# A change to a kernel

A Trainium2 kernel in raw Bass. Each change is traced through the code before it is run; then its result is given, and at the end why.

## The inputs

From the reference program:

~~~python
kernel_name = 'mk_macaron_d1_jaxref_r8_aafb87'
_drawn_inputs = setup_inputs
def setup_inputs(seed: int=0):
    np.random.seed(seed)
    _w = jnp.asarray
    def _L0_attn_setup():
        import jax, jax.numpy as jnp
        import numpy as np
        B, T, V = (4, 512, 128)
        DECAY_INIT = 3.0
        key = jax.random.key(seed)
        k_x, = jax.random.split(key, 1)
        x = jax.random.normal(k_x, (B, T, V), dtype=jnp.float32)
        return {'x': x, 'decay_logit': jnp.asarray(DECAY_INIT, dtype=jnp.float32), 'out_scale': jnp.asarray(0.1, dtype=jnp.float32), 'q_scale': jnp.ones((V,), dtype=jnp.float32), 'k_scale': jnp.ones((V,), dtype=jnp.float32)}
    _L0_attn_in = _L0_attn_setup()
    def _L0_ffn_setup():
        import jax, jax.numpy as jnp
        import numpy as np
        B, S, H, D, E = (4, 128, 128, 512, 8)
        key = jax.random.key(seed)
        ks = jax.random.split(key, 12)
        def init(k, shape, fan_in):
            return jax.random.normal(k, shape, jnp.float32) / np.float32(np.sqrt(fan_in))
        return {'x': jax.random.normal(ks[0], (B, S, H), jnp.float32), 'Wq': init(ks[1], (H, H), H), 'bq': jnp.zeros((H,), jnp.float32), 'Wk': init(ks[2], (H, H), H), 'bk': jnp.zeros((H,), jnp.float32), 'Wv': init(ks[3], (H, H), H), 'bv': jnp.zeros((H,), jnp.float32), 'Wo': init(ks[4], (H, H), H), 'bo': jnp.zeros((H,), jnp.float32), 'Wg': init(ks[5], (H, E), H), 'bg': jnp.zeros((E,), jnp.float32), 'W1': init(ks[6], (E, H, D), H), 'b1': jnp.zeros((E, D), jnp.float32), 'W2': init(ks[7], (E, D, H), D), 'b2': jnp.zeros((E, H), jnp.float32)}
    _L0_ffn_in = _L0_ffn_setup()
    _d = {'L0_attn_x': _L0_attn_in['x'], 'L0_attn_decay_logit': _L0_attn_in['decay_logit'], 'L0_attn_out_scale': _L0_attn_in['out_scale'], 'L0_attn_q_scale': _L0_attn_in['q_scale'], 'L0_attn_k_scale': _L0_attn_in['k_scale'], 'L0_ffn_Wq': _L0_ffn_in['Wq'], 'L0_ffn_bq': _L0_ffn_in['bq'], 'L0_ffn_Wk': _L0_ffn_in['Wk'], 'L0_ffn_bk': _L0_ffn_in['bk'], 'L0_ffn_Wv': _L0_ffn_in['Wv'], 'L0_ffn_bv': _L0_ffn_in['bv'], 'L0_ffn_Wo': _L0_ffn_in['Wo'], 'L0_ffn_bo': _L0_ffn_in['bo'], 'L0_ffn_Wg': _L0_ffn_in['Wg'], 'L0_ffn_bg': _L0_ffn_in['bg'], 'L0_ffn_W1': _L0_ffn_in['W1'], 'L0_ffn_b1': _L0_ffn_in['b1'], 'L0_ffn_W2': _L0_ffn_in['W2'], 'L0_ffn_b2': _L0_ffn_in['b2']}
    _x0 = _d['L0_attn_x']
    _d['L0_attn_x'] = jax.random.normal(jax.random.fold_in(jax.random.key(seed), 1), (8, 256, 128), dtype=_x0.dtype)
    del _x0
    return _d
def setup_inputs(seed=0):
    import zlib
    import numpy as np
    out = dict(_drawn_inputs(seed))
    spreads = {'L0_attn_q_scale': (1.0, 0.2),
     'L0_attn_k_scale': (1.0, 0.2),
     'L0_ffn_bq': (0.0, 0.8),
     'L0_ffn_bk': (0.0, 0.8),
     'L0_ffn_bv': (0.0, 0.1),
     'L0_ffn_bo': (0.0, 0.1),
     'L0_ffn_bg': (0.0, 0.779),
     'L0_ffn_b1': (0.0, 0.406),
     'L0_ffn_b2': (0.0, 0.278)}
    factors = {}
    for name, (base, spread) in spreads.items():
        noise = np.random.default_rng([zlib.crc32(name.encode()), seed]).standard_normal(out[name].shape)
        drawn = base * np.exp(spread * noise) if base else spread * noise
        out[name] = jnp.asarray(drawn.astype(out[name].dtype))
    for name, factor in factors.items():
        out[name] = (out[name] * factor).astype(out[name].dtype)
    return out
~~~

## The kernel

This version passes the check below. Parts that the changes do not touch are left out, as marked.

~~~python
from contextlib import ExitStack
import concourse.bass as bass
from concourse import mybir
F32 = mybir.dt.float32
F32R = mybir.dt.float32r
ALU = mybir.AluOpType
ACT = mybir.ActivationFunctionType
AX_X = mybir.AxisListType.X
P = 128
NCH = 4
CH = 512
TL = CH // P
SEQ = 256
NB = CH // SEQ
NE = 8
DQ = 4
UNITS = NE * DQ
PHASES = 2 * NCH
EPS = 1e-5
LAG = 3
NU = 2
# ... lines 22 to 30 stand in the diff
AT_AT = (13, 15)
AT_C, AT_A, AT_LG, AT_GT = 17, 19, 22, 26
AT_FOLD = 7
AT_RNORM = 8
AT_VT = 12
# ... lines 36 to 43 stand in the diff
            return ctx.enter_context(nc.sbuf_tensor(name, shape, dt))
        def bank(name):
            return ctx.enter_context(nc.psum_tensor(name, [P, 512], F32))
# ... lines 47 to 75 stand in the diff
        v = sb("v", [P, TL, P])
        st_p = sb("st_p", [P, TL, 6])
        mv_p = sb("mv_p", [P, TL, 2])
        rs_p = sb("rs_p", [P, 2, TL])
        st_r = sb("st_r", [P, TL, 6])
        mv_r = sb("mv_r", [P, TL, 2])
        rs_r = sb("rs_r", [P, 2, TL])
        uT = sb("uT", [P, CH])
        qT = sb("qT", [P, CH])
        kT = sb("kT", [P, CH])
# ... lines 86 to 90 left out
        attn = sb("attn", [P, NB, 2, SEQ])
        attnT = sb("attnT", [P, NB, 2, SEQ])
        cT = sb("cT", [P, CH])
        facc = sb("facc", [P, 2, CH])
        zhi = sb("zhi", [P, 2, CH], F32R)
        zlo = sb("zlo", [P, 2, CH], F32R)
        lg = sb("lg", [P, TL, NE])
        lmx = sb("lmx", [P, TL])
        lsh = sb("lsh", [P, TL, NE])
        lex = sb("lex", [P, TL, NE])
        lsm = sb("lsm", [P, TL])
        lrc = sb("lrc", [P, TL])
        gts = sb("gts", [P, TL, NE])
        gT = sb("gT", [NE, CH])
        gbc = sb("gbc", [P, 2, NE, CH])
        hF = sb("hF", [P, NHF, CH])
        hhi = sb("hhi", [P, NHS, CH], F32R)
        hlo = sb("hlo", [P, NHS, CH], F32R)
        gated = sb("gated", [P, 2, CH])
        rqT = sb("rqT", [P, CH])
        rkT = sb("rkT", [P, CH])
        pT = sb("pT", [P, NB, 384])
        up_ps = [bank(f"up_ps{i}") for i in range(NU)]
# ... lines 114 to 132 stand in the diff
        up_ready, relu_done = sem("up_ready"), sem("relu_done")
        hi_act_done, hi_vec_done, lo_done = sem("hi_act_done"), sem("hi_vec_done"), sem("lo_done")
        down_ready, gate_done, sum_done = sem("down_ready"), sem("gate_done"), sem("sum_done")
        p_stat, p_var, p_eps, p_rstd, p_u = (sem(f"p_{n}") for n in ("stat", "var", "eps", "rstd", "u"))
        r_stat, r_var, r_eps, r_rstd, r_v = (sem(f"r_{n}") for n in ("stat", "var", "eps", "rstd", "v"))
        uT_ready, uT_done = sem("uT_ready"), sem("uT_done")
        q_ready, q_done = sem("q_ready"), sem("q_done")
        k_ready, k_done = sem("k_ready"), sem("k_done")
        sc_ready, smx_done, nmx_done = sem("sc_ready"), sem("smx_done"), sem("nmx_done")
        exp_done, rsum_done, attn_done = sem("exp_done"), sem("rsum_done"), sem("attn_done")
        at_ready, at_done = sem("at_ready"), sem("at_done")
        c_ready, c_done = sem("c_ready"), sem("c_done")
        a_ready, z_done, zhi_done, zlo_done = sem("a_ready"), sem("z_done"), sem("zhi_done"), sem("zlo_done")
        lg_ready, lg_done, lmx_done, lsh_done = sem("lg_ready"), sem("lg_done"), sem("lmx_done"), sem("lsh_done")
        lex_done, lsm_done, lrc_done, gts_done = sem("lex_done"), sem("lsm_done"), sem("lrc_done"), sem("gts_done")
        gT_ready, gT_done = sem("gT_ready"), sem("gT_done")
        gates_out = sem("gates_out")
        gbc_in = [sem(f"gbc_in{i}") for i in range(2)]
        fold_ready, fold_done = sem("fold_ready"), sem("fold_done")
        vT_ready, rqk_done = sem("vT_ready"), sem("rqk_done")
        rsc_ready, pT_done = sem("rsc_ready"), sem("pT_done")
        r_ready, rx_done = sem("r_ready"), sem("rx_done")
        stored = sem("stored")
        per_phase = {True: HI_ON_ACT.count(True), False: HI_ON_ACT.count(False)}
        def hi_count(j, n, on_act):
            return per_phase[on_act] * j + HI_ON_ACT[:n + 1].count(on_act)
        def rows_of(chunk):
            return xs[:, bass.ds(chunk * TL, TL), :] if not isinstance(chunk, int) else \
                xs[:, chunk * TL:(chunk + 1) * TL, :]
# ... lines 162 to 185 stand in the diff
                if k >= 2:
                    sp.wait_ge(gbc_in[par], 16 * (k // 2))
                sp.dma_start(gates_dram[par], gT[:, :]).then_inc(gates_out, 16)
                sp.wait_ge(gates_out, 16 * (k + 1))
                if k >= 2:
                    sp.wait_ge(gate_done, NE * (k - 1))
                sp.dma_start(gbc[:, par, :, :], gates_dram[par:par + 1].to_broadcast([P, NE, CH])
                             ).then_inc(gbc_in[par], 16)
# ... lines 194 to 202 stand in the diff
            for j in range(PHASES):
                if j > NCH:
                    store(j - 1)
                if j + 1 < PHASES:
                    spread_gates(j + 1)
            store(PHASES - 1)
            sp.wait_ge(stored, 16 * NCH)
        @block.tensor
        def _(pe):
            def up(j, n):
# ... lines 213 to 219 stand in the diff
                    pe.wait_ge(relu_done, T - NU + 1)
# ... lines 221 to 228 stand in the diff
                if j == 0 and d == 0:
                    pe.wait_ge(wlo_done, 2 * e + 2)
# ... lines 231 to 243 stand in the diff
                    last = pe.transpose(dst[:, t * P:(t + 1) * P], src_of(t), ident)
                last.then_inc(done, 1)
            def p_uT(k):
                pe.wait_ge(p_u, k + 1)
                if k >= 1:
                    pe.wait_ge(gT_done, k)
# ... lines 250 to 259 stand in the diff
                keys = kT[:, b * SEQ:(b + 1) * SEQ]
                for i in range(2):
                    last = pe.matmul(p_ps[1 - b][:, i * SEQ:(i + 1) * SEQ],
                                     qT[:, b * SEQ + i * P:b * SEQ + (i + 1) * P], keys, start=True, stop=True)
                last.then_inc(sc_ready, 1)
            def p_attnT(k, b):
                pe.wait_ge(attn_done, NB * k + b + 1)
                for kt in range(2):
                    for i in range(2):
                        at = kt * SEQ + i * P
                        last = pe.transpose(p_ps[1 - b][:, at:at + P], attn[:, b, i, kt * P:(kt + 1) * P], ident)
                last.then_inc(at_ready, 1)
            def p_context(k):
                pe.wait_ge(at_done, NB * (k + 1))
                for b in range(NB):
                    for kt in range(2):
                        last = pe.matmul(p_ps[1][:, b * SEQ:(b + 1) * SEQ], u[:, 2 * b + kt, :],
                                         attnT[:, b, kt, :], start=(kt == 0), stop=(kt == 1))
                last.then_inc(c_ready, 1)
            def p_project(k):
                pe.wait_ge(c_done, k + 1)
                if k == 0:
                    pe.wait_ge(wvo_done, 1)
                pe.matmul(p_ps[0][:, :], wvo[:, :], cT[:, :], start=True, stop=True).then_inc(a_ready, 1)
            def p_logits(k):
# ... lines 285 to 291 stand in the diff
                for t in range(TL):
                    last = pe.transpose(p_ps[0][0:NE, t * P:(t + 1) * P], gts[:, t, :], ident)
                last.then_inc(gT_ready, 1)
            def fold(j):
                pe.wait_ge(sum_done, NE * (j + 1))
                if 1 <= j <= NCH:
                    pe.wait_ge(rx_done, j)
                elif j > NCH:
                    pe.wait_ge(fold_done, j)
                transpose_tiles(r_ps[0], lambda t: facc[:, j % 2, t * P:(t + 1) * P], fold_ready)
            def r_vT(c):
                pe.wait_ge(r_v, c + 1)
                transpose_tiles(r_ps[1], lambda t: v[:, t, :], vT_ready)
            def r_scores(c, b):
                pe.wait_ge(rqk_done, c + 1)
                o = b * SEQ
                pe.matmul(r_ps[b][:, 0:P], rkT[:, o:o + P], rqT[:, o:o + P], start=True, stop=True)
                pe.matmul(r_ps[b][:, P:P + SEQ], rkT[:, o + P:o + SEQ], rqT[:, o:o + SEQ],
                          start=True, stop=True).then_inc(rsc_ready, 1)
            def r_retrieve(c):
                pe.wait_ge(pT_done, NB * (c + 1))
                for b in range(NB):
                    t0 = r_ps[0][:, (2 * b) * P:(2 * b + 1) * P]
                    t1 = r_ps[0][:, (2 * b + 1) * P:(2 * b + 2) * P]
                    pe.matmul(t0, pT[:, b, 0:P], v[:, 2 * b, :], start=True, stop=False)
# ... lines 317 to 334 stand in the diff
            for b in range(NB):
# ... lines 336 to 344 stand in the diff
                    up(j, n)
                    if n >= LAG:
# ... lines 347 to 352 stand in the diff
                        if j <= NCH:
                            if n == AT_VT:
                                r_vT(j - 1)
                            if n in AT_RSC:
                                r_scores(j - 1, AT_RSC.index(n))
                            if n == AT_R:
                                r_retrieve(j - 1)
                    k = j + 1
                    if k < PHASES:
# ... lines 362 to 374 left out
                            p_project(k)
                        if n == AT_LG:
                            p_logits(k)
                        if n == AT_GT:
                            p_gatesT(k)
            for n in range(UNITS - LAG, UNITS):
                down(PHASES - 1, n)
# ... lines 382 to 414 stand in the diff
                    act.wait_ge(z_done, k)
# ... lines 416 to 426 stand in the diff
                if k >= 1:
                    act.wait_ge(attn_done, NB * (k - 1) + b + 1)
                for i in range(2):
                    last = act.activation(ex[:, b, i, :], p_ps[1 - b][:, i * SEQ:(i + 1) * SEQ], ACT.Exp,
                                          bias=nmx[:, b, i:i + 1], scale=SCALE, accum_out=esum[:, b, i:i + 1])
                last.then_inc(exp_done, 1)
            def p_attnT(k, b):
                act.wait_ge(at_ready, NB * k + b + 1)
                act.copy(attnT[:, b, :, :].rearrange("p a s -> p (a s)"), p_ps[1 - b][:, :]).then_inc(at_done, 1)
            def p_context(k):
                act.wait_ge(c_ready, k + 1)
                act.copy(cT[:, :], p_ps[1][:, :]).then_inc(c_done, 1)
            def p_gate_exp(k):
                act.wait_ge(lsh_done, k + 1)
                act.activation(lex[:, :, :], lsh[:, :, :], ACT.Exp).then_inc(lex_done, 1)
            def p_gatesT(k):
                act.wait_ge(gT_ready, k + 1)
                if k >= 1:
                    act.wait_ge(gates_out, 16 * k)
# ... lines 446 to 460 stand in the diff
            act.copy(wvo[:, :], down_ps[0][:, 0:P]).then_inc(wvo_done, 1)
            for b in range(NB):
                p_exp(0, b)
            for b in range(NB):
                p_attnT(0, b)
# ... lines 466 to 478 stand in the diff
                        if n == 24:
                            act.wait_ge(dcy_vec, 2)
                            act.activation(dcy[:, 3:4], dcy[:, 2:3], ACT.Exp, scale=-1.0).then_inc(dcy_act, 1)
                            act.wait_ge(dcy_act, 1)
# ... lines 483 to 489 stand in the diff
                    if k < PHASES:
                        if n == AT_UT:
                            p_uT(k)
                        if n == AT_Q:
                            p_q(k)
                        if n == AT_K:
                            p_k(k)
# ... lines 497 to 502 left out
                        if n == AT_LG:
                            p_gate_exp(k)
                        if n == AT_GT:
                            p_gatesT(k)
        @block.vector
        def _(dve):
            def hi(j, n):
                T = UNITS * j + n
                if T >= NHS:
                    dve.wait_ge(down_ready, T - NHS + 1)
                dve.wait_ge(relu_done, T + 1)
                dve.tensor_copy(hhi[:, T % NHS, :], hF[:, T % NHF, :]).then_inc(hi_vec_done, 1)
            def lo(j, n):
# ... lines 516 to 521 stand in the diff
            def gate(j, e):
                G = NE * j + e
                dve.wait_ge(down_ready, UNITS * j + DQ * (e + 1))
                if e == 0:
                    dve.wait_ge(gbc_in[j % 2], 16 * (j // 2 + 1))
# ... lines 527 to 533 stand in the diff
                    last = dve.bn_stats(st[:, t, :], row_tile(chunk, t))
                last.then_inc(stat, 1)
                dve.wait_ge(stat, count)
                for t in range(TL):
                    last = dve.bn_aggr(mv[:, t, :], st[:, t, :])
                last.then_inc(var, 1)
                dve.wait_ge(var, count)
                dve.tensor_scalar(rs[:, 0, :], mv[:, :, 1], EPS, None, ALU.add).then_inc(eps, 1)
            def norm_apply(chunk, count, dst, mv, rs, rstd, done):
                dve.wait_ge(rstd, count)
                for t in range(TL):
                    last = dve.tensor_scalar(dst[:, t, :], row_tile(chunk, t), mv[:, t, 0:1], rs[:, 1, t:t + 1],
                                             ALU.subtract, ALU.mult)
                last.then_inc(done, 1)
            def p_norm_stats(k):
                c = k % NCH
                if k == 1:
                    dve.wait_ge(xrest_in, 16)
                if k >= NCH:
                    dve.wait_ge(rx_done, c + 1)
                norm_stats(c, k + 1, st_p, mv_p, rs_p, p_stat, p_var, p_eps)
            def p_norm(k):
                if k >= 1:
                    dve.wait_ge(c_ready, k)
                norm_apply(k % NCH, k + 1, u, mv_p, rs_p, p_rstd, p_u)
            def p_max(k, b):
                dve.wait_ge(sc_ready, NB * k + b + 1)
                dve.tensor_reduce(smx[:, b, :], p_ps[1 - b][:, :].rearrange("p (i s) -> p i s", i=2),
                                  AX_X, ALU.max).then_inc(smx_done, 1)
                dve.wait_ge(smx_done, NB * k + b + 1)
                dve.tensor_scalar(nmx[:, b, :], smx[:, b, :], -SCALE, None, ALU.mult).then_inc(nmx_done, 1)
            def p_attn(k, b):
# ... lines 566 to 568 left out
                for i in range(2):
                    last = dve.tensor_scalar(attn[:, b, i, :], ex[:, b, i, :], rsum[:, b, i:i + 1], None, ALU.mult)
                last.then_inc(attn_done, 1)
            def p_z(k):
                par = k % 2
                dve.wait_ge(a_ready, k + 1)
                if k == 0:
                    dve.wait_ge(bvo_done, 1)
                dve.scalar_tensor_tensor(out=facc[:, par, :], in0=p_ps[0][:, :], scalar=bvo[:, 0:1],
                                         in1=uT[:, :], op0=ALU.add, op1=ALU.add).then_inc(z_done, 1)
                dve.wait_ge(z_done, k + 1)
                dve.tensor_copy(zhi[:, par, :], facc[:, par, :]).then_inc(zhi_done, 1)
            def p_zlo(k):
                par = k % 2
                dve.wait_ge(zhi_done, k + 1)
                dve.tensor_tensor(zlo[:, par, :], facc[:, par, :], zhi[:, par, :].bitcast(F32),
# ... lines 585 to 594 stand in the diff
                dve.tensor_tensor(lsh[:, :, :], lg[:, :, :], lmx[:, :].unsqueeze(2).to_broadcast([P, TL, NE]),
                                  ALU.subtract).then_inc(lsh_done, 1)
            def p_gate_norm(k):
                dve.wait_ge(lex_done, k + 1)
                dve.tensor_reduce(lsm[:, :], lex[:, :, :], AX_X, ALU.add).then_inc(lsm_done, 1)
                dve.wait_ge(lsm_done, k + 1)
                dve.reciprocal(lrc[:, :], lsm[:, :]).then_inc(lrc_done, 1)
                dve.wait_ge(lrc_done, k + 1)
                dve.tensor_tensor(gts[:, :, :], lex[:, :, :], lrc[:, :].unsqueeze(2).to_broadcast([P, TL, NE]),
                                  ALU.mult).then_inc(gts_done, 1)
            def fold(j):
                dve.wait_ge(fold_ready, j + 1)
                rows = rows_of(j % NCH)
                dve.scalar_tensor_tensor(out=rows, in0=r_ps[0][:, :].rearrange("p (t h) -> p t h", t=TL),
                                         scalar=0.5, in1=rows, op0=ALU.mult, op1=ALU.add).then_inc(fold_done, 1)
# ... lines 610 to 613 left out
                norm_apply(c, c + 1, v, mv_r, rs_r, r_rstd, r_v)
            def r_decay(c, b):
                dve.wait_ge(rsc_ready, NB * c + b + 1)
                dve.wait_ge(dmask_done, 1)
                dve.tensor_tensor(pT[:, b, :], r_ps[b][:, 0:384], dmask[:, :], ALU.mult).then_inc(pT_done, 1)
            def r_add(c):
# ... lines 620 to 649 stand in the diff
                        if j <= NCH:
                            if n == AT_RNORM:
                                r_norm_stats(j - 1)
                            if n == AT_RNORM + 2:
                                r_norm(j - 1)
                            if n in AT_RSC:
# ... lines 656 to 658 left out
                    if k < PHASES:
# ... lines 660 to 671 left out
                        if n == AT_LG:
                            p_gate_shift(k)
                        if n == AT_LG + 1:
                            p_gate_norm(k)
                    if j == 0 and n == 26:
                        dve.wait_ge(dcy_act, 2)
                        dve.wait_ge(dcy_vec, 3)
# ... lines 679 to 685 stand in the diff
                    m = n - LAG - 1
                    if m >= 0 and m % DQ == DQ - 1:
                        gate(j, m // DQ)
                    elif m < 0 and (m + UNITS) % DQ == DQ - 1 and j >= 1:
                        gate(j - 1, NE - 1)
            gate(PHASES - 1, NE - 1)
            fold(PHASES - 1)
        @block.gpsimd
        def _(pool):
            def rstd(count, rs, eps, done):
                pool.wait_ge(eps, count)
# ... lines 697 to 706 stand in the diff
                pool.wait_ge(gate_done, G + 1)
                if G >= 1:
                    pool.wait_ge(sum_done, G)
                acc = facc[:, j % 2, :]
                pool.tensor_tensor(acc, acc, gated[:, e % 2, :], ALU.add).then_inc(sum_done, 1)
            pool.memset(mhalf[:, :], -0.5).then_inc(mhalf_set, 1)
# ... lines 713 to 716 left out
            for j in range(PHASES):
                if j + 1 < PHASES:
                    rstd(j + 2, rs_p, p_eps, p_rstd)
                if j >= 1:
                    add(j - 1, NE - 1)
                    if j <= NCH:
                        rstd(j, rs_r, r_eps, r_rstd)
                for e in range(NE - 1):
                    if j == 0 and e + 2 < NE:
                        split_w_lo(e + 2)
# ... lines 727 to 755 stand in the diff
~~~

## The check

Each version is built for the chip and then run in the instruction-level simulator with its race detector on. The run must end, and the outputs must be finite and agree with the reference within bounds. A version can fail by a data race, a semaphore race, a deadlock, NaN or inf, wrong values, a read of memory that it has not written, or a refusal by the build. The simulator fills memory that was never written with NaN and refuses most reads of bytes that still belong to an earlier tile. The race detector takes semaphore waits and drains, with what follows from them, as order. Queue order serves between TensorE's matmuls and transposes, except in the row-tile case below; on another engine it does not order a compute instruction's write after an earlier compute instruction's read, whatever the distance. It also counts as data races, when nothing orders them, two engines on one PSUM bank and 32-partition quadrant, reads included; two matmuls from different row tiles of one tiling mode into one bank and quadrant; and two Pool instructions in which different Q7 cores both read or both write the same 16 partitions, the cores being counted from each operand's start partition. A wait on an engine's compute instruction covers its earlier compute instructions. Most reads of SBUF or PSUM bytes last written under another tensor's name are refused, padding included.

## Change 1, to the kernel above

~~~diff
--- before.py
+++ after.py
@@ -22,9 +22,11 @@
 NWR = 4
 NHF = 4
 NHS = 4
-ROW_B1, ROW_B2 = 0, 32
-ROW_BQ, ROW_BK, ROW_BV, ROW_BO, ROW_QS, ROW_KS = range(40, 46)
-NROWS = 46
+COL_B1, COL_B2 = 0, 32
+COL_BQ, COL_BK, COL_BV, COL_BO, COL_QS, COL_KS, COL_DECAY, COL_OSCALE = range(40, 48)
+COL_BG = 48
+NCOLS = COL_BG + NE
+NATTN = 4 * P + NE
 AT_NORM = 0
 AT_UT, AT_Q, AT_K = 5, 7, 8
 AT_SC = (9, 10)
@@ -36,8 +38,7 @@
 AT_RSC = (14, 16)
 AT_R = 19
 HI_ON_ACT = [n % 2 == 0 for n in range(UNITS)]
-def macaron(nc, x, decay_logit, out_scale, q_scale, k_scale, Wq, bq, Wk, bk, Wv, bv, Wo, bo,
-            Wg, bg, W1, b1, W2, b2, shapes, gates_dram, out):
+def macaron(nc, x, experts, attn_weights, params, identity, decay_shapes, gates_dram, out):
     ctx = ExitStack()
     with ctx:
         def sb(name, shape, dt=F32):
@@ -47,29 +48,21 @@
         def sem(name):
             return ctx.enter_context(nc.semaphore(name))
         xs = sb("xs", [P, NCH * TL, P])
-        w1raw = sb("w1raw", [P, NWR, CH])
-        w2raw = sb("w2raw", [P, NWR, CH])
+        wraw = sb("wraw", [P, NWR, 2, CH])
         w1hi = sb("w1hi", [P, NE, CH], F32R)
         w1lo = sb("w1lo", [P, NE, CH], F32R)
         w2hi = sb("w2hi", [P, NE, CH], F32R)
         w2lo = sb("w2lo", [P, NE, CH], F32R)
-        wq = sb("wq", [P, P])
-        wk = sb("wk", [P, P])
-        wv = sb("wv", [P, P])
-        wo = sb("wo", [P, P])
-        wvT = sb("wvT", [P, P])
+        wattn = sb("wattn", [P, NATTN])
+        wq, wk, wvT, wo = (wattn[:, i * P:(i + 1) * P] for i in range(4))
+        wg = wattn[:, 4 * P:NATTN]
         wvo = sb("wvo", [P, P])
         bvo = sb("bvo", [P, 1])
-        wg = sb("wg", [P, NE])
-        bg_all = sb("bg_all", [P, NE])
-        prow = sb("prow", [NROWS, P])
-        pcol = sb("pcol", [P, NROWS])
-        shp = sb("shp", [P, P + 2 * 384])
-        ident = shp[:, 0:P]
-        expo = shp[:, P:P + 384]
-        causal = shp[:, P + 384:P + 768]
+        pcol = sb("pcol", [P, NCOLS])
+        ident_t = sb("ident_t", [P, P])
+        ident = ident_t[:, :]
+        shp = sb("shp", [P, 2, 384])
         dcy = sb("dcy", [P, 8])
-        oscale = sb("oscale", [P, 1])
         dmask = sb("dmask", [P, 384])
         mhalf = sb("mhalf", [P, TL])
         u = sb("u", [P, TL, P])
@@ -114,19 +107,16 @@
         down_ps = [bank(f"down_ps{i}") for i in range(2)]
         p_ps = [bank(f"p_ps{i}") for i in range(2)]
         r_ps = [bank(f"r_ps{i}") for i in range(2)]
+        x0_in = sem("x0_in")
+        ident_in = sem("ident_in")
+        wattn_in = sem("wattn_in")
+        params_in = sem("params_in")
         shapes_in = sem("shapes_in")
-        x0_in = sem("x0_in")
         xrest_in = sem("xrest_in")
-        prow_in = sem("prow_in")
-        wattn_in = sem("wattn_in")
-        bcast_in = sem("bcast_in")
-        w1_in = [sem(f"w1_in{e}") for e in range(NE)]
-        w2_in = [sem(f"w2_in{e}") for e in range(NE)]
+        w_in = [sem(f"w_in{e}") for e in range(NE)]
         mhalf_set = sem("mhalf_set")
         whi_done = sem("whi_done")
         wlo_done = sem("wlo_done")
-        pcolT_ready, pcol_done = sem("pcolT_ready"), sem("pcol_done")
-        wvT_ready, wvT_done = sem("wvT_ready"), sem("wvT_done")
         wvo_ready, wvo_done = sem("wvo_ready"), sem("wvo_done")
         bvo_ready, bvo_done = sem("bvo_ready"), sem("bvo_done")
         dcy_vec, dcy_act, dmask_done = sem("dcy_vec"), sem("dcy_act"), sem("dmask_done")
@@ -162,24 +152,16 @@
         def row_tile(chunk, t):
             return xs[:, bass.ds(chunk * TL + t, 1), :] if not isinstance(chunk, int) else \
                 xs[:, chunk * TL + t, :]
-        def dram_rows(t, chunk0, n):
-            return t.rearrange("b s h -> (b s) h").rearrange("(t p) h -> p t h", p=P)[
-                :, chunk0 * TL:(chunk0 + n) * TL, :]
         block = ctx.enter_context(nc.Block())
         @block.sync
         def _(sp):
-            sp.dma_start(rows_of(0), dram_rows(x, 0, 1)).then_inc(x0_in, 16)
-            sp.dma_start(shp[:, :], shapes).then_inc(shapes_in, 16)
-            for w, dst in ((Wq, wq), (Wk, wk), (Wv, wv), (Wo, wo), (Wg, wg)):
-                sp.dma_start(dst[:, :], w).then_inc(wattn_in, 16)
+            sp.dma_start(rows_of(0), x[:, 0:TL, :]).then_inc(x0_in, 16)
+            sp.dma_start(ident, identity).then_inc(ident_in, 16)
+            sp.dma_start(pcol[:, :], params).then_inc(params_in, 16)
             def load_expert(e):
                 if e >= NWR:
-                    sp.wait_ge(wlo_done, 2 * (e - NWR) + 1)
-                sp.dma_start(w1raw[:, e % NWR, :], W1[e]).then_inc(w1_in[e], 16)
-                if e >= NWR:
                     sp.wait_ge(wlo_done, 2 * (e - NWR) + 2)
-                sp.dma_start(w2raw[:, e % NWR, :].rearrange("p (c h) -> p c h", c=DQ),
-                             W2[e].rearrange("(c p) h -> p c h", p=P)).then_inc(w2_in[e], 16)
+                sp.dma_start(wraw[:, e % NWR, :, :], experts[:, e, :, :]).then_inc(w_in[e], 16)
             def spread_gates(k):
                 par = k % 2
                 sp.wait_ge(gT_done, k + 1)
@@ -194,9 +176,11 @@
             def store(j):
                 c = j % NCH
                 sp.wait_ge(fold_done, j + 1)
-                sp.dma_start(dram_rows(out, c, 1), rows_of(c)).then_inc(stored, 16)
+                sp.dma_start(out[:, c * TL:(c + 1) * TL, :], rows_of(c)).then_inc(stored, 16)
             for e in range(NWR):
                 load_expert(e)
+            sp.dma_start(xs[:, TL:, :], x[:, TL:, :]).then_inc(xrest_in, 16)
+            sp.dma_start(shp[:, :, :], decay_shapes).then_inc(shapes_in, 16)
             spread_gates(0)
             for e in range(NWR, NE):
                 load_expert(e)
@@ -213,7 +197,7 @@
                 e, d = divmod(n, DQ)
                 T = UNITS * j + n
                 if n == 0:
-                    pe.wait_ge(zlo_done, j + 1)
+                    pe.wait_ge(zhi_done, j + 1)
                 if j == 0 and d == 0:
                     pe.wait_ge(wlo_done, 2 * e + 1)
                 if T >= NU:
@@ -221,8 +205,10 @@
                 dst = up_ps[n % NU][:, :]
                 cols = slice(P * d, P * d + P)
                 pe.matmul(dst, w1lo[:, e, cols], zhi[:, j % 2, :], start=True, stop=False)
-                pe.matmul(dst, w1hi[:, e, cols], zlo[:, j % 2, :], start=False, stop=False)
-                pe.matmul(dst, w1hi[:, e, cols], zhi[:, j % 2, :], start=False, stop=True).then_inc(up_ready, 1)
+                pe.matmul(dst, w1hi[:, e, cols], zhi[:, j % 2, :], start=False, stop=False)
+                if n == 0:
+                    pe.wait_ge(zlo_done, j + 1)
+                pe.matmul(dst, w1hi[:, e, cols], zlo[:, j % 2, :], start=False, stop=True).then_inc(up_ready, 1)
             def down(j, n):
                 e, d = divmod(n, DQ)
                 T = UNITS * j + n
@@ -231,13 +217,14 @@
                 G = NE * j + e
                 if d == 0 and G >= 2:
                     pe.wait_ge(gate_done, G - 1)
-                pe.wait_ge(lo_done, T + 1)
+                pe.wait_ge(hi_act_done if HI_ON_ACT[n] else hi_vec_done, hi_count(j, n, HI_ON_ACT[n]))
                 dst = down_ps[e % 2][:, :]
                 cols = slice(P * d, P * d + P)
                 h = T % NHS
                 pe.matmul(dst, w2lo[:, e, cols], hhi[:, h, :], start=(d == 0), stop=False)
-                pe.matmul(dst, w2hi[:, e, cols], hlo[:, h, :], start=False, stop=False)
-                pe.matmul(dst, w2hi[:, e, cols], hhi[:, h, :], start=False, stop=(d == DQ - 1)
+                pe.matmul(dst, w2hi[:, e, cols], hhi[:, h, :], start=False, stop=False)
+                pe.wait_ge(lo_done, T + 1)
+                pe.matmul(dst, w2hi[:, e, cols], hlo[:, h, :], start=False, stop=(d == DQ - 1)
                           ).then_inc(down_ready, 1)
             def transpose_tiles(dst, src_of, done):
                 for t in range(TL):
@@ -250,10 +237,10 @@
                 transpose_tiles(p_ps[0], lambda t: u[:, t, :], uT_ready)
             def p_q(k):
                 pe.wait_ge(uT_done, k + 1)
-                pe.matmul(p_ps[1][:, :], wq[:, :], uT[:, :], start=True, stop=True).then_inc(q_ready, 1)
+                pe.matmul(p_ps[1][:, :], wq, uT[:, :], start=True, stop=True).then_inc(q_ready, 1)
             def p_k(k):
                 pe.wait_ge(uT_done, k + 1)
-                pe.matmul(p_ps[0][:, :], wk[:, :], uT[:, :], start=True, stop=True).then_inc(k_ready, 1)
+                pe.matmul(p_ps[0][:, :], wk, uT[:, :], start=True, stop=True).then_inc(k_ready, 1)
             def p_scores(k, b):
                 pe.wait_ge(q_done, k + 1)
                 pe.wait_ge(k_done, k + 1)
@@ -285,7 +272,7 @@
                 pe.wait_ge(z_done, k + 1)
                 for t in range(TL):
                     last = pe.matmul(p_ps[1][:, t * NE:(t + 1) * NE], facc[:, k % 2, t * P:(t + 1) * P],
-                                     wg[:, :], start=True, stop=True)
+                                     wg, start=True, stop=True)
                 last.then_inc(lg_ready, 1)
             def p_gatesT(k):
                 pe.wait_ge(gts_done, k + 1)
@@ -317,18 +304,14 @@
                     pe.matmul(t0, pT[:, b, P:2 * P], v[:, 2 * b + 1, :], start=False, stop=True)
                     last = pe.matmul(t1, pT[:, b, 2 * P:3 * P], v[:, 2 * b + 1, :], start=True, stop=True)
                 last.then_inc(r_ready, 1)
-            pe.wait_ge(shapes_in, 16)
+            pe.wait_ge(ident_in, 16)
             p_uT(0)
-            pe.wait_ge(wattn_in, 16 * 5)
+            pe.wait_ge(wattn_in, 16)
             p_q(0)
             p_k(0)
-            pe.wait_ge(prow_in, 16 * 8)
-            pe.transpose(up_ps[0][:, 0:NROWS], prow[:, :], ident[0:NROWS, 0:NROWS]).then_inc(pcolT_ready, 1)
-            pe.transpose(up_ps[1][:, 0:P], wv[:, :], ident).then_inc(wvT_ready, 1)
-            pe.wait_ge(wvT_done, 1)
-            pe.matmul(down_ps[0][:, 0:P], wvT[:, :], wo[:, :], start=True, stop=True).then_inc(wvo_ready, 1)
-            pe.wait_ge(pcol_done, 1)
-            pe.matmul(down_ps[1][:, 0:1], wo[:, :], pcol[:, ROW_BV:ROW_BV + 1], start=True, stop=True
+            pe.matmul(down_ps[0][:, 0:P], wvT, wo, start=True, stop=True).then_inc(wvo_ready, 1)
+            pe.wait_ge(params_in, 16)
+            pe.matmul(down_ps[1][:, 0:1], wo, pcol[:, COL_BV:COL_BV + 1], start=True, stop=True
                       ).then_inc(bvo_ready, 1)
             for b in range(NB):
                 p_scores(0, b)
@@ -336,9 +319,6 @@
                 p_attnT(0, b)
             p_context(0)
             p_project(0)
-            p_logits(0)
-            p_gatesT(0)
-            pe.wait_ge(wvo_done, 1)
             pe.wait_ge(bvo_done, 1)
             for j in range(PHASES):
                 for n in range(UNITS):
@@ -347,6 +327,10 @@
                         down(j, n - LAG)
                     elif j >= 1:
                         down(j - 1, UNITS + n - LAG)
+                    if j == 0 and n == 0:
+                        p_logits(0)
+                    if j == 0 and n == 2:
+                        p_gatesT(0)
                     if j >= 1:
                         if n == AT_FOLD:
                             fold(j - 1)
@@ -382,33 +366,25 @@
             fold(PHASES - 1)
         @block.scalar
         def _(act):
-            for row, src in ((ROW_B1, b1.rearrange("e (c d) -> (e c) d", c=DQ)), (ROW_B2, b2)):
-                act.dma_start(prow[row:row + src.shape[0], :], src).then_inc(prow_in, 16)
-            for row, src in ((ROW_BQ, bq), (ROW_BK, bk), (ROW_BV, bv), (ROW_BO, bo),
-                             (ROW_QS, q_scale), (ROW_KS, k_scale)):
-                act.dma_start(prow[row:row + 1, :], src.rearrange("(a h) -> a h", a=1)).then_inc(prow_in, 16)
-            act.dma_start(bg_all[:, :], bg.rearrange("(a e) -> a e", a=1).to_broadcast([P, NE])).then_inc(bcast_in, 16)
-            act.dma_start(dcy[:, 0:1], decay_logit.to_broadcast([P, 1])).then_inc(bcast_in, 16)
-            act.dma_start(oscale[:, :], out_scale.to_broadcast([P, 1])).then_inc(bcast_in, 16)
-            act.dma_start(xs[:, TL:, :], dram_rows(x, 1, NCH - 1)).then_inc(xrest_in, 16)
+            act.dma_start(wattn[:, :], attn_weights).then_inc(wattn_in, 16)
             def relu(j, n):
                 T = UNITS * j + n
                 act.wait_ge(up_ready, T + 1)
                 if T >= NHF:
                     act.wait_ge(lo_done, T - NHF + 1)
                 act.activation(hF[:, T % NHF, :], up_ps[n % NU][:, :], ACT.Relu,
-                               bias=pcol[:, ROW_B1 + n:ROW_B1 + n + 1]).then_inc(relu_done, 1)
+                               bias=pcol[:, COL_B1 + n:COL_B1 + n + 1]).then_inc(relu_done, 1)
             def hi(j, n):
                 T = UNITS * j + n
+                act.wait_ge(up_ready, T + 1)
                 if T >= NHS:
                     act.wait_ge(down_ready, T - NHS + 1)
-                act.wait_ge(relu_done, T + 1)
-                act.copy(hhi[:, T % NHS, :], hF[:, T % NHF, :]).then_inc(hi_act_done, 1)
+                act.activation(hhi[:, T % NHS, :], up_ps[n % NU][:, :], ACT.Relu,
+                               bias=pcol[:, COL_B1 + n:COL_B1 + n + 1]).then_inc(hi_act_done, 1)
             def split_w_hi(e):
-                act.wait_ge(w1_in[e], 16)
-                act.copy(w1hi[:, e, :], w1raw[:, e % NWR, :]).then_inc(whi_done, 1)
-                act.wait_ge(w2_in[e], 16)
-                act.copy(w2hi[:, e, :], w2raw[:, e % NWR, :]).then_inc(whi_done, 1)
+                act.wait_ge(w_in[e], 16)
+                act.copy(w1hi[:, e, :], wraw[:, e % NWR, 0, :]).then_inc(whi_done, 1)
+                act.copy(w2hi[:, e, :], wraw[:, e % NWR, 1, :]).then_inc(whi_done, 1)
             def p_uT(k):
                 act.wait_ge(uT_ready, k + 1)
                 if k >= 1:
@@ -416,11 +392,11 @@
                 act.copy(uT[:, :], p_ps[0][:, :]).then_inc(uT_done, 1)
             def p_q(k):
                 act.wait_ge(q_ready, k + 1)
-                act.activation(qT[:, :], p_ps[1][:, :], ACT.Identity, bias=pcol[:, ROW_BQ:ROW_BQ + 1]
+                act.activation(qT[:, :], p_ps[1][:, :], ACT.Identity, bias=pcol[:, COL_BQ:COL_BQ + 1]
                                ).then_inc(q_done, 1)
             def p_k(k):
                 act.wait_ge(k_ready, k + 1)
-                act.activation(kT[:, :], p_ps[0][:, :], ACT.Identity, bias=pcol[:, ROW_BK:ROW_BK + 1]
+                act.activation(kT[:, :], p_ps[0][:, :], ACT.Identity, bias=pcol[:, COL_BK:COL_BK + 1]
                                ).then_inc(k_done, 1)
             def p_exp(k, b):
                 act.wait_ge(nmx_done, NB * k + b + 1)
@@ -446,15 +422,11 @@
                 act.copy(gT[:, :], p_ps[0][0:NE, :]).then_inc(gT_done, 1)
             def r_qk(c):
                 act.wait_ge(vT_ready, c + 1)
-                act.activation(rqT[:, :], r_ps[1][:, :], ACT.Copy, scale=pcol[:, ROW_QS:ROW_QS + 1])
-                act.activation(rkT[:, :], r_ps[1][:, :], ACT.Copy, scale=pcol[:, ROW_KS:ROW_KS + 1]
+                act.activation(rqT[:, :], r_ps[1][:, :], ACT.Copy, scale=pcol[:, COL_QS:COL_QS + 1])
+                act.activation(rkT[:, :], r_ps[1][:, :], ACT.Copy, scale=pcol[:, COL_KS:COL_KS + 1]
                                ).then_inc(rqk_done, 1)
             p_uT(0)
-            act.wait_ge(pcolT_ready, 1)
-            act.copy(pcol[:, :], up_ps[0][:, 0:NROWS]).then_inc(pcol_done, 1)
-            act.wait_ge(wvT_ready, 1)
-            act.copy(wvT[:, :], up_ps[1][:, 0:P]).then_inc(wvT_done, 1)
-            act.wait_ge(pcol_done, 1)
+            act.wait_ge(params_in, 16)
             p_q(0)
             p_k(0)
             act.wait_ge(wvo_ready, 1)
@@ -466,13 +438,15 @@
             split_w_hi(0)
             p_context(0)
             split_w_hi(1)
-            p_gate_exp(0)
-            p_gatesT(0)
             for j in range(PHASES):
                 for n in range(UNITS):
-                    relu(j, n)
                     if HI_ON_ACT[n]:
                         hi(j, n)
+                    relu(j, n)
+                    if j == 0 and n == 0:
+                        p_gate_exp(0)
+                    if j == 0 and n == 2:
+                        p_gatesT(0)
                     if j == 0:
                         if n % 3 == 1 and n // 3 + 2 < NE:
                             split_w_hi(n // 3 + 2)
@@ -483,7 +457,8 @@
                             act.activation(dcy[:, 4:5], dcy[:, 3:4], ACT.Ln, bias=1.0).then_inc(dcy_act, 1)
                         if n == 27:
                             act.wait_ge(dcy_vec, 4)
-                            act.activation(dmask[:, :], expo, ACT.Exp, scale=dcy[:, 6:7]).then_inc(dcy_act, 1)
+                            act.wait_ge(shapes_in, 16)
+                            act.activation(dmask[:, :], shp[:, 0, :], ACT.Exp, scale=dcy[:, 6:7]).then_inc(dcy_act, 1)
                     if 1 <= j <= NCH and n == AT_VT:
                         r_qk(j - 1)
                     k = j + 1
@@ -516,6 +491,7 @@
                 T = UNITS * j + n
                 if T >= NHS:
                     dve.wait_ge(down_ready, T - NHS + 1)
+                dve.wait_ge(relu_done, T + 1)
                 dve.wait_ge(hi_act_done if HI_ON_ACT[n] else hi_vec_done, hi_count(j, n, HI_ON_ACT[n]))
                 dve.tensor_tensor(hlo[:, T % NHS, :], hF[:, T % NHF, :], hhi[:, T % NHS, :].bitcast(F32),
                                   ALU.subtract).then_inc(lo_done, 1)
@@ -527,7 +503,7 @@
                 if G >= 2:
                     dve.wait_ge(sum_done, G - 1)
                 dve.scalar_tensor_tensor(out=gated[:, e % 2, :], in0=down_ps[e % 2][:, :],
-                                         scalar=pcol[:, ROW_B2 + e:ROW_B2 + e + 1],
+                                         scalar=pcol[:, COL_B2 + e:COL_B2 + e + 1],
                                          in1=gbc[:, j % 2, e, :], op0=ALU.add, op1=ALU.mult).then_inc(gate_done, 1)
             def norm_stats(chunk, count, st, mv, rs, stat, var, eps):
                 for t in range(TL):
@@ -585,10 +561,8 @@
                                   ALU.subtract).then_inc(zlo_done, 1)
             def p_gate_shift(k):
                 dve.wait_ge(lg_ready, k + 1)
-                if k == 0:
-                    dve.wait_ge(bcast_in, 48)
                 dve.tensor_tensor(lg[:, :, :], p_ps[1][:, 0:TL * NE].rearrange("p (t e) -> p t e", t=TL),
-                                  bg_all[:, :].unsqueeze(1).to_broadcast([P, TL, NE]), ALU.add).then_inc(lg_done, 1)
+                                  pcol[:, COL_BG:COL_BG + NE].unsqueeze(1).to_broadcast([P, TL, NE]), ALU.add).then_inc(lg_done, 1)
                 dve.wait_ge(lg_done, k + 1)
                 dve.tensor_reduce(lmx[:, :], lg[:, :, :], AX_X, ALU.max).then_inc(lmx_done, 1)
                 dve.wait_ge(lmx_done, k + 1)
@@ -620,30 +594,31 @@
                 dve.wait_ge(r_ready, c + 1)
                 rows = rows_of(c)
                 dve.scalar_tensor_tensor(out=rows, in0=r_ps[0][:, :].rearrange("p (t h) -> p t h", t=TL),
-                                         scalar=oscale[:, 0:1], in1=rows, op0=ALU.mult, op1=ALU.add
+                                         scalar=pcol[:, COL_OSCALE:COL_OSCALE + 1], in1=rows, op0=ALU.mult, op1=ALU.add
                                          ).then_inc(rx_done, 1)
             dve.wait_ge(x0_in, 16)
             p_norm_stats(0)
             p_norm(0)
             dve.wait_ge(bvo_ready, 1)
-            dve.wait_ge(pcol_done, 1)
-            dve.tensor_tensor(bvo[:, :], down_ps[1][:, 0:1], pcol[:, ROW_BO:ROW_BO + 1], ALU.add).then_inc(bvo_done, 1)
+            dve.wait_ge(params_in, 16)
+            dve.tensor_tensor(bvo[:, :], down_ps[1][:, 0:1], pcol[:, COL_BO:COL_BO + 1], ALU.add).then_inc(bvo_done, 1)
             for b in range(NB):
                 p_max(0, b)
             for b in range(NB):
                 p_attn(0, b)
             p_z(0)
             p_zlo(0)
-            p_gate_shift(0)
-            p_gate_norm(0)
-            dve.wait_ge(bcast_in, 48)
-            dve.tensor_scalar(dcy[:, 1:2], dcy[:, 0:1], -1.0, None, ALU.mult).then_inc(dcy_vec, 1)
+            dve.tensor_scalar(dcy[:, 1:2], pcol[:, COL_DECAY:COL_DECAY + 1], -1.0, None, ALU.mult).then_inc(dcy_vec, 1)
             dve.wait_ge(dcy_vec, 1)
-            dve.tensor_tensor(dcy[:, 2:3], dcy[:, 0:1], dcy[:, 1:2], ALU.max).then_inc(dcy_vec, 1)
-            dve.tensor_scalar(dcy[:, 5:6], dcy[:, 0:1], 0.0, None, ALU.min).then_inc(dcy_vec, 1)
+            dve.tensor_tensor(dcy[:, 2:3], pcol[:, COL_DECAY:COL_DECAY + 1], dcy[:, 1:2], ALU.max).then_inc(dcy_vec, 1)
+            dve.tensor_scalar(dcy[:, 5:6], pcol[:, COL_DECAY:COL_DECAY + 1], 0.0, None, ALU.min).then_inc(dcy_vec, 1)
             for j in range(PHASES):
                 k = j + 1
                 for n in range(UNITS):
+                    if j == 0 and n == 0:
+                        p_gate_shift(0)
+                    if j == 0 and n == 1:
+                        p_gate_norm(0)
                     if j >= 1:
                         if n == AT_FOLD:
                             fold(j - 1)
@@ -679,7 +654,7 @@
                         dve.tensor_tensor(dcy[:, 6:7], dcy[:, 5:6], dcy[:, 4:5], ALU.subtract).then_inc(dcy_vec, 1)
                     if j == 0 and n == 29:
                         dve.wait_ge(dcy_act, 3)
-                        dve.tensor_tensor(dmask[:, :], dmask[:, :], causal, ALU.mult).then_inc(dmask_done, 1)
+                        dve.tensor_tensor(dmask[:, :], dmask[:, :], shp[:, 1, :], ALU.mult).then_inc(dmask_done, 1)
                     if not HI_ON_ACT[n]:
                         hi(j, n)
                     lo(j, n)
@@ -697,10 +672,10 @@
                 pool.tensor_tensor(rs[:, 1, :], rs[:, 0, :], mhalf[:, :], ALU.pow).then_inc(done, 1)
             def split_w_lo(e):
                 pool.wait_ge(whi_done, 2 * e + 1)
-                pool.tensor_tensor(w1lo[:, e, :], w1raw[:, e % NWR, :], w1hi[:, e, :].bitcast(F32), ALU.subtract
+                pool.tensor_tensor(w1lo[:, e, :], wraw[:, e % NWR, 0, :], w1hi[:, e, :].bitcast(F32), ALU.subtract
                                    ).then_inc(wlo_done, 1)
                 pool.wait_ge(whi_done, 2 * e + 2)
-                pool.tensor_tensor(w2lo[:, e, :], w2raw[:, e % NWR, :], w2hi[:, e, :].bitcast(F32), ALU.subtract
+                pool.tensor_tensor(w2lo[:, e, :], wraw[:, e % NWR, 1, :], w2hi[:, e, :].bitcast(F32), ALU.subtract
                                    ).then_inc(wlo_done, 1)
             def add(j, e):
                 G = NE * j + e
@@ -727,29 +702,37 @@
                     add(j, e)
             add(PHASES - 1, NE - 1)
 SCALE = float(P) ** -0.5
-_INS = ["L0_attn_x", "L0_attn_decay_logit", "L0_attn_out_scale", "L0_attn_q_scale", "L0_attn_k_scale",
-        "L0_ffn_Wq", "L0_ffn_bq", "L0_ffn_Wk", "L0_ffn_bk", "L0_ffn_Wv", "L0_ffn_bv", "L0_ffn_Wo",
-        "L0_ffn_bo", "L0_ffn_Wg", "L0_ffn_bg", "L0_ffn_W1", "L0_ffn_b1", "L0_ffn_W2", "L0_ffn_b2"]
 def kernel(**inputs):
     import numpy as np
     import concourse.bacc as bacc
     from concourse.bass_utils import run_bass_kernel_spmd as run
-    nc = bacc.Bacc("TRN2", target_bir_lowering=False, num_devices=1)
-    arrays, args = {}, []
-    for name in _INS:
-        a = np.ascontiguousarray(inputs[name])
-        if a.ndim == 0:
-            a = a.reshape(1, 1)
-        arrays[f"in_{name}"] = a
-        args.append(nc.dram_tensor(f"in_{name}", a.shape, mybir.dt.from_np(a.dtype), kind="ExternalInput").ap())
+    def ffn(name):
+        return np.asarray(inputs["L0_ffn_" + name])
+    def attn(name):
+        return np.asarray(inputs["L0_attn_" + name])
+    x = attn("x")
+    x_rows = np.ascontiguousarray(x.reshape(-1, P, P).transpose(1, 0, 2))
+    w1 = ffn("W1").transpose(1, 0, 2)
+    w2 = ffn("W2").reshape(NE, DQ, P, P).transpose(2, 0, 1, 3).reshape(P, NE, CH)
+    experts = np.ascontiguousarray(np.stack([w1, w2], axis=2))
+    attn_weights = np.concatenate([ffn("Wq"), ffn("Wk"), ffn("Wv").T, ffn("Wo"), ffn("Wg")], axis=1)
+    vectors = [ffn("b1").reshape(NE * DQ, P), ffn("b2")]
+    vectors += [a.reshape(1, P) for a in (ffn("bq"), ffn("bk"), ffn("bv"), ffn("bo"),
+                                          attn("q_scale"), attn("k_scale"))]
+    everywhere = [attn("decay_logit").reshape(1), attn("out_scale").reshape(1), ffn("bg")]
+    params = np.concatenate([np.concatenate(vectors).T,
+                             np.broadcast_to(np.concatenate(everywhere), (P, 2 + NE))], axis=1)
     s = np.arange(P)[:, None]
     diff = np.concatenate([s - np.arange(P)[None, :], s + P - np.arange(SEQ)[None, :]], axis=1)
-    shapes = np.concatenate([np.eye(P), np.maximum(diff - 1, 0), diff > 0], axis=1).astype(np.float32)
-    arrays["shapes"] = shapes
-    args.append(nc.dram_tensor("shapes", shapes.shape, F32, kind="ExternalInput").ap())
+    decay_shapes = np.stack([np.maximum(diff - 1, 0), diff > 0], axis=1).astype(np.float32)
+    nc = bacc.Bacc("TRN2", target_bir_lowering=False, num_devices=1)
+    arrays = {"x_rows": x_rows, "experts": experts, "attn_weights": attn_weights, "params": params,
+              "identity": np.eye(P, dtype=np.float32), "decay_shapes": decay_shapes}
+    arrays = {name: np.ascontiguousarray(a) for name, a in arrays.items()}
+    args = [nc.dram_tensor(name, a.shape, mybir.dt.from_np(a.dtype), kind="ExternalInput").ap()
+            for name, a in arrays.items()]
     args.append(nc.dram_tensor("gates_scratch", (2, NE, CH), F32, kind="Internal").ap())
-    x = inputs["L0_attn_x"]
-    args.append(nc.dram_tensor("out_0", tuple(x.shape), F32, kind="ExternalOutput").ap())
+    args.append(nc.dram_tensor("out_rows", x_rows.shape, F32, kind="ExternalOutput").ap())
     macaron(nc, *args)
     r = run(nc, [arrays], core_ids=[0])
-    return r.results[0]["out_0"]
+    return r.results[0]["out_rows"].transpose(1, 0, 2).reshape(x.shape)
~~~

### Trace

1. The diff, hunk by hunk.
 - Constants: `ROW_*` become `COL_*`, with `COL_DECAY`, `COL_OSCALE`, `COL_BG`, `NCOLS`, `NATTN`.
 - Signature: packed DRAM inputs.
 - SBUF: `wraw` replaces `w1raw`/`w2raw`; `wattn` holds five weights; `pcol` is loaded directly; `ident_t` and `shp` are split; `prow`, `bg_all`, `oscale` go.
 - Semaphores: new `ident_in`, `params_in`, `w_in[e]`; the old load and transpose semaphores go.
 - SP: new loads; one DMA per expert; `xrest` and `decay_shapes` after four experts; store layout.
 - PE: `up` and `down` matmuls reordered with mid-group waits; prologue transposes removed; `p_logits(0)` and `p_gatesT(0)` move into phase 0.
 - ACT: `hi` reads `up_ps` and precedes `relu`; gate work moves into phase 0.
 - DVE: `lo` gains a `relu_done` wait; `pcol` operands; gate work moves.
 - Pool: `wraw` operands. Host: packing and unpacking.

2. Packing. `vectors` has 32 + 8 + 6 = 46 rows, transposed to 46 columns; `everywhere` adds 1 + 1 + 8, giving 56. `NCOLS = 48 + 8 = 56`. `range(40, 48)` gives eight values for eight names, so decay is 46, out_scale 47, bg 48..55, as packed. b1 reshaped to 32 rows has row e*4+d = n, matching `COL_B1 + n`. `attn_weights` is 4*128 + 8 = 520 = `NATTN`; slice 2 is `Wv.T`, so `matmul(.., wvT, wo)` gives Wv@Wo, which is what the removed transpose fed. W1 becomes [h, e, d]; W2 becomes [p, e, (c h)], the old `w2raw` layout. `experts[:, e, :, :]` is [128, 2, 512], equal to `wraw[:, slot, :, :]`. x is (t, p, h) turned to (p, t, h), and the return inverts it. Argument order follows the `arrays` dict and matches the signature. `decay_shapes` is [128, 2, 384]. All consistent.

3. Who writes each operand before its first read? `ident`: PE waits `ident_in` 16 before `p_uT(0)`. `wattn`: PE waits 16, one DMA. `pcol`: PE waits `params_in` before the bvo matmul, ACT before `p_q(0)`, DVE before `bvo`; every later reader on those engines follows. `p_gate_shift`'s dropped `bcast_in` wait is therefore replaced. `shp[:, 0, :]`: ACT waits `shapes_in` at n = 27. `shp[:, 1, :]`: DVE waits `dcy_act` 3, incremented by the ACT instruction behind that wait, so the DMA is ordered too. `xs[:, TL:]`: DVE still waits `xrest_in`. Column 0 of `dcy` is now unwritten, and the printed readers take 1 to 6 only.

4. Expert slots. Load e = 4 waits `wlo_done` 2, both Pool subtractions of expert 0; those follow `whi_done` 1 and 2, so ACT's reads are over as well. e = 7 waits 8. Both halves of `w_in[e]` land on 16, and `split_w_hi` waits for it. Is there a cycle through SP? `spread_gates(0)` stands before load 4 and needs `gT_done` 1, which now occurs in ACT at n = 2; `split_w_hi(4)` is at n = 7, later. Expert 7's load needs `split_w_lo(3)`, which follows `add(0, 0)`; that needs `gate(0, 0)` at DVE n = 7, whereas `split_w_hi(7)` is at n = 16. The last, `split_w_lo(7)`, follows `add(0, 4)`, fed by the gate at n = 23; `up` needs expert 7 at n = 28. No cycle.

5. Moved gate work in phase 0. PE: `up(0)`, `p_logits(0)`, `up(1)`, `up(2)`, `p_gatesT(0)`. `up(0)` needs `zhi_done` 1, `wlo_done` 1, `zlo_done` 1; DVE runs `p_z(0)` and `p_zlo(0)` before blocking on `lg_ready`. Pool's prologue is left out, but its loop starts splitting at e + 2, so experts 0 and 1 belong there; it does not meet the moved work. ACT n = 0: `hi`, `relu`, then `p_gate_exp(0)` waits `lsh_done`, from DVE n = 0. DVE n = 1 waits `lex_done`; before it `lo(0,0)` needs only ACT's hi and relu, issued ahead of the exp. PE `up(2)` needs `relu_done` 1. `p_gatesT(0)` waits `gts_done`; ACT's copy follows relu(2), whose `up(2)` precedes it. Pool's `rstd(2)` waits on DVE's second statistics, whose only new predecessor is `p_gate_shift(0)`, which needs nothing from that rstd. All proceed.

6. Banks in the same stretch. `p_logits(0)` writes `p_ps[1]`; its last reader, the cT copy, is ordered by `c_done` in `p_project`. `p_gatesT(0)` writes `p_ps[0]`; DVE's read in `p_z` is ordered by `z_done`. The next `p_ps[0]` write, `p_uT(1)` at n = 5, waits `gT_done` 1; `p_q(1)` on `p_ps[1]` follows `gts_done`, which covers the lg read. `facc[:, 0]`: Pool's first add waits a gate, which waits `gbc_in`, which follows gT and so the logits. The removed `pe.wait_ge(wvo_done, 1)` survives inside `p_project(0)`; `bvo_done` still guards `down_ps[1]`.

7. New `hi` reading `up_ps`. Can `up(T+2)` overwrite the bank while it reads? `up` waits `relu_done` T + 1, and relu(T) comes after hi(T) on ACT; the wait on a compute instruction covers the earlier compute ones. DVE does not touch `up_ps`. Writing `hhi[T % 4]` needs hi's old readers gone: at T = 4 it waits `down_ready` 1; down(0) increments on its third matmul, after `lo_done` 1, so both PE's and DVE's reads are past. At T = 4 PE's order is up(3), down(0), up(4), so hi(4) waits on nothing later. The last, T = 254 for ACT, waits 251, same shape. Both hi and relu apply the same bias and function, so `hF - hhi` is still the rounding residue. ScalarE writing F32R from PSUM fp32 replaces a ScalarE copy into the same buffer; element aligned and in SBUF.

8. Is `lo` now early? `hi_act_done` no longer implies hF was written. The added `dve.wait_ge(relu_done, T + 1)` closes that. relu(T) waits `lo_done` T - 3 before reusing hF; DVE's odd hi precedes its lo. At T = 4: lo_done 1 needs relu(0) and hi(0), both earlier. Closed.

9. `up`/`down` sums. The three products are the same set; start stays on the first, stop and the increment on the last. `up` n = 0 needs zhi, then zlo before the third matmul; later units follow in PE order. `down` waits for hi by `hi_count`: j = 7, n = 31 gives 16*7 + 16 = 128 on the vector semaphore, which reaches 128. The hlo wait precedes its use. `w2hi` is covered by `wlo_done` 2e + 2. Between the matmuls of a group no other PE group opens in that bank: the waits add none. The Trainium skill (PSUM — Partial Sum Buffer) makes `first_mm` clear a bank's bits, and only the first matmul carries it.

10. Same-engine write-after-read on DVE: `p_norm_stats(1)` overwrites `mv_p` read by `p_norm(0)`; p_u goes to PE and DVE has since waited `bvo_ready`, issued after PE's p_u wait. The dcy block moves nothing past a reader; its three vector increments are in order, and ACT's wait for 2 comes far later.

11. SBUF shrinks (`wv`, `bg_all`, `prow`, `oscale` go, `pcol` grows 40 bytes), and semaphores fall in number. The Trainium skill (DMA: Bandwidth & Descriptors) asks for the full 16 before data counts as landed, and each input load here owns its semaphore with a full wait.

12. Weighing: no fault is met in the printed lines. The riskiest new access is ACT's `hi` reading `up_ps[n % NU]` apart from `relu`, closed by `pe.wait_ge(relu_done, T - NU + 1)` with relu placed after hi, and by the new `relu_done` wait in `lo`. The forecast is a pass; the remaining doubt lies in the left-out lines.

Verdict before the run: it passes the check (chance of passing: 90 in 100).

### Result

The version passed the check.

## Why change 1 passed

A near version failed with a data race:

~~~text
RaceCondition: Single-core race (core 0)
READ(hF) without proper synchronization with prior op WRITE(hF) which is Activation instruction #18, but this READ is only synchronized with Activation instructions through #17.
Prior Instruction I-3038 : ACT Activation wait:S[up_ready]>=1 out=[dt.float32@hF_set:[[2048, 128], [1, 512]]] in=[dt.float32@up_ps0_set:[[512, 128], [1, 512]], dt.float32@pcol_set:[[56, 128], [1, 1]], 1, 0] func=ActivationFunctionType.Relu  update:S[relu_done]++1
[cut]
~~~

From that version to this one:

~~~diff
--- before.py
+++ after.py
@@ -492,4 +492,5 @@
                 if T >= NHS:
                     dve.wait_ge(down_ready, T - NHS + 1)
+                dve.wait_ge(relu_done, T + 1)
                 dve.wait_ge(hi_act_done if HI_ON_ACT[n] else hi_vec_done, hi_count(j, n, HI_ON_ACT[n]))
                 dve.tensor_tensor(hlo[:, T % NHS, :], hF[:, T % NHF, :], hhi[:, T % NHS, :].bitcast(F32),
~~~

The easiest place to break was `lo` on the Vector engine. It subtracts `hhi` from `hF`. Before the change, ACT's `hi` waited `relu_done` and read `hF`, so the even-`n` wait on `hi_act_done` also covered the relu that wrote `hF`. Now `hi(j, n)` reads `up_ps[n % NU]` itself and is issued before `relu(j, n)`. Its increment therefore says nothing of the later write to `hF`. `dve.wait_ge(relu_done, T + 1)` in `lo` restores the order.

The near version lacks exactly that line. Its message names the prior write: Activation instruction #18, waiting `S[up_ready]>=1`, function Relu, writing `hF` and updating `relu_done`: `relu(0, 0)`. The READ was synchronized only through #17, likely `hi(0, 0)`; the reader is likely `lo(0, 0)`, which the message does not name. Odd `n` were safe: Vector's own `hi` waits `relu_done`.

The rule, from the message and the check's statement, is that a wait on an engine's compute instruction covers that one and its earlier compute instructions, not later ones.

The reverse hazard, `up` refilling the bank while `hi` reads it, is held by `pe.wait_ge(relu_done, T - NU + 1)`, because `hi` precedes `relu` on ACT.

On a chip. No chip run of this version is shown, and a pass in the simulator leaves that open.

The trace in hindsight. The forecast was right. Step 8 decided it, naming the `relu_done` wait that the near version lacked; step 7 closed the bank reuse.

Step 5 has false words: "whose only new predecessor is `p_gate_shift(0)`". The removed prologue calls show that `p_gate_shift(0)` and `p_gate_norm(0)` both preceded the phase loop before, so neither is a new predecessor; the conclusion that nothing stalls stands.

Where the second statistics are issued, Pool's prologue, and the splits of experts 0 and 1 rest on left-out lines (steps 4 and 5). The pass settles those doubts for the simulator only.

To carry over. When a producer pair on one engine is reordered so that the signalled instruction now comes first, check every consumer that relied on that signal to cover the other; it needs a wait that covers the later write.
